# Cross-attention with normalised heads, then a fixed-point GELU feed-forward

A Trainium2 kernel in raw Bass, and a series of changes to it. Each change is traced through the code, then its result is given.

The kernel handles 4096 tokens as 32 tiles of 128, two tiles per attention step over 16 steps, and then runs the feed-forward in 8 groups of 512 tokens. Five engine queues are written separately, and counted semaphores alone order them: the sync engine loads and stores, the tensor engine transposes and multiplies into PSUM, the scalar engine does the exponentials, the GELU lookups, the rounding of the matmul sums and several copies out of PSUM, and the vector and Pool engines do most of the rest. In the feed-forward each group has two units. `hidden` fills `banks_s[u]`, `round_hidden` reads it into `hz[u]`, the vector and Pool engines interpolate GELU between two table values and round it into `act_q[u]`, and `down` accumulates both units in `bank_o`. `round_out_ff` and `f_out` then round that sum and add it to `x_all`, and `y_ready` releases both the store and the next use of `bank_o`.

## The inputs

The reference program's inputs, by name, type and shape:

~~~text
x: float32 [64, 64, 128]
ctx_1024: float32 [64, 64, 128]
L0_xattn_Wq: float32 [128, 128]
L0_xattn_bq: float32 [128]
L0_xattn_Wkv: float32 [256, 128]
L0_xattn_bkv: float32 [256]
L0_xattn_q_gamma: float32 [8]
L0_xattn_k_gamma: float32 [8]
L0_ffn_w1: float32 [128, 512]
L0_ffn_b1: float32 [512]
L0_ffn_w2: float32 [512, 128]
L0_ffn_b2: float32 [128]
~~~

## The kernel

This version passes the check below. Parts that the changes do not touch are left out, as marked.

~~~python
from contextlib import ExitStack
import numpy as np
import concourse.bass as bass
from concourse import mybir
F32 = mybir.dt.float32
F16 = mybir.dt.float16
I32 = mybir.dt.int32
ALU = mybir.AluOpType
ACT = mybir.ActivationFunctionType
AX = mybir.AxisListType
P = 128
BATCH, SEQ, DIM = 64, 64, 128
TOKENS = BATCH * SEQ
HEADS, DH = 16, 8
FF = 512
TILES = TOKENS // P
STEPS = TILES // 2
PAIRS = HEADS // 2
ROWS = 32
KT = HEADS * ROWS // P
SIDE = 2 * HEADS * ROWS
K_BASE = SIDE + ROWS
VW = 16
GT = 4
GROUPS = TILES // GT
GTOK = GT * P
CH = FF // P
UNITS = 2
UW = CH // UNITS * GTOK
SAFE_SCORE = 60.0
LOWEST_SHIFT = -60000.0
LN_EPS = 1e-5
RMS_EPS = 1.1920928955078125e-07
FIX = 256.0
ROUND = 12582912.0
SEG = 64
def xattn_ffn(nc, x_d, ctx_d, wq_d, bq_d, wkv_d, bkv_d, gq_d, gk_d, w1_d, b1_d, w2_d, b2_d, out_d):
# ... lines 38 to 42 left out
    def runs(n, count):
        return not isinstance(n, int) or 0 <= n < count
    ctx = ExitStack()
    with ctx:
        def sb(name, shape, dt=F32):
            return ctx.enter_context(nc.sbuf_tensor(name, shape, dt))
        def ps(name, shape, dt=F32):
            return ctx.enter_context(nc.psum_tensor(name, shape, dt))
# ... lines 51 to 98 left out
        def side(which):
            return parts[:, K_BASE * which:K_BASE * which + SIDE].rearrange("p (t r) -> p t r", t=2)
        def slot(which, n):
            return parts[:, K_BASE * which:K_BASE * which + SIDE].rearrange("p (g s d) -> p g s d", s=4, d=DH)[:, :, n, :]
        def both(offset, stride):
            return parts[:, offset:offset + 2 * stride].rearrange("p (w r) -> p w r", w=2)[:, :, 0:SIDE].rearrange(
                "p w (g s d) -> p w g s d", s=4, d=DH)
# ... lines 106 to 130 left out
        bank_qkT = g_hi[:, 512:1024].bitcast(F16)
        bank_o = ps("bank_o", [P, 512])
        banks_s = [ps(f"banks_s{t}", [P, 1024]) for t in range(2)]
        def bank_s(i):
            return banks_s[i // 2][:, 512 * (i % 2):512 * (i % 2 + 1)]
        names = """wqkv_loaded small_loaded ffw_loaded identity_set identity_ready consts_set consts_ready
            b_zeroed v_zeroed parts_zeroed blocks_set w_transposed w_ready setup_dve gqk_ready bqk_ready ffn_ready
            x_loaded c_loaded c_free ln_stats ln_var ln_rstd xn_centred xn_ready
            in_t in_t_copied qk_proj qk_squared ms_ready ms_logged rms_ready qk_normed q_scaled
            hi_ready shift_ready lo_ready parts_t parts_t_copied0 parts_t_copied1 scores_ready probs_ready v_proj v_evac
            pv_done outT_copied out_back den_ready attn_ready x1_ready
            bound_sq_ready g_done g_loaded g_stats g_moments g_var g_rstd g_centred g_xn g_in_t g_in_copied
            g_qk g_squared g_ms g_logged g_rms g_normed g_scaled g_high g_parts_t g_parts_copied g_scores g_max
            ln2_stats ln2_var ln2_rstd xn2_ready x2_t x2_t_copied h_first hz_first h_proj hz_ready
            seg_ready frac_ready glo_ready ghi_ready rise_ready slope_done gelu0_done gelu1_done actq0_ready actq1_ready
            actq0_used ff_proj ffr_ready y_ready y_stored""".split()
        S = {n: ctx.enter_context(nc.semaphore(n)) for n in names}
        def wait(eng, name, value):
            if not isinstance(value, int) or value > 0:
                eng.wait_ge(S[name], value)
        def wait_alone(eng, name, value):
            wait(eng, name, value)
            if not isinstance(value, int):
                eng.nop(nofuse=True)
        block = ctx.enter_context(nc.Block())
        SAFE_BITS = int(np.float32((SAFE_SCORE / DH) ** 2).view(np.int32))
        def guarded(eng, tile_stages):
            eng.wait_ge(S["bound_sq_ready"], 1)
            bits = eng.value_load(bound_sq[0:1, 0:1].bitcast(I32))
            with eng.If(bits > SAFE_BITS):
                with eng.Fori(0, TILES) as t:
                    tile_stages(t)
                eng.wait_ge(S["g_done"], TILES + 1)
        def tok(step_or_group, tile, tiles_per):
            return bass.ds((step_or_group * tiles_per + tile) * P, P)
        LOOP_FROM, LOOP_TO = 2, STEPS - 4
        @block.sync
        def _(sp):
            def load_x(s):
                wait(sp, "x_loaded", s * 16)
                sp.dma_start(x_all[:, bass.ds(s * 2 * P, 2 * P)].rearrange("p (t d) -> p t d", t=2),
                             x_tok[:, bass.ds(s * 2, 2), :]).then_inc(S["x_loaded"], 16)
            def load_c(s, par):
                wait(sp, "c_loaded", s * 16)
                wait(sp, "c_free", s * 16 if not isinstance(s, int) or s > 1 else 0)
                sp.dma_start(c_in[par][:], c_tok[:, bass.ds(s * 2, 2), :]).then_inc(S["c_loaded"], 16)
            load_x(0)
            for gg in range(2):
                for half in range(2):
                    at = B_Q + 64 * gg + 32 * half
                    sp.dma_start(b_rows[:, at:at + 32].rearrange("p (i d) -> p i d", d=DH),
                                 bq_d[64 * gg:64 * gg + 64].rearrange("(i f d) -> f i d", f=2, d=DH)[half].unsqueeze(0).to_broadcast([3, 4, DH])).then_inc(S["small_loaded"], 16)
            for dst, src in (
                             (bkv_rep[:], bkv_d.unsqueeze(0).to_broadcast([P, 2 * DIM])),
                             (gq_rep[:], gq_d.unsqueeze(0).to_broadcast([P, DH])),
                             (gk_rep[:], gk_d.unsqueeze(0).to_broadcast([P, DH]))):
                sp.dma_start(dst, src).then_inc(S["small_loaded"], 16)
            load_c(0, 0)
            load_x(1)
            load_c(1, 1)
            load_x(2)
            load_x(3)
            for dst, src in ((w1[:], w1_d), (w2[:], w2_v),
                             (b_rows[:, B_1:B_2], b1_d.unsqueeze(0).to_broadcast([3, FF])),
                             (b_rows[:, B_2:B_END], b2_d.unsqueeze(0).to_broadcast([3, DIM]))):
                sp.dma_start(dst, src).then_inc(S["ffw_loaded"], 16)
            def guard(t):
                sp.wait_ge(S["g_done"], t + 1)
                sp.dma_start(x_guard[:], x_tok[:, t, :]).then_inc(S["g_loaded"], 16)
                sp.dma_start(c_guard[:], c_tok[:, t, :]).then_inc(S["g_loaded"], 16)
            guarded(sp, guard)
            with sp.Fori(1, STEPS // 2 - 1) as j:
                load_c(2 * j, 0)
                load_x(2 * j + 2)
                load_c(2 * j + 1, 1)
                load_x(2 * j + 3)
            load_c(STEPS - 2, 0)
            load_c(STEPS - 1, 1)
            with sp.Fori(0, GROUPS) as g:
                sp.wait_ge(S["y_ready"], g + 1)
                sp.dma_start(out_tok[:, bass.ds(g * GT, GT), :],
                             x_all[:, bass.ds(g * GTOK, GTOK)].rearrange("p (t d) -> p t d", t=GT)).then_inc(S["y_stored"], 16)
            sp.wait_ge(S["y_stored"], 16 * GROUPS)
        @block.gpsimd
        def _(pool):
            g = nc.gpsimd
            g.memset(ident[:], 0.0).then_inc(S["identity_set"], 1)
            pool.wait_ge(S["identity_set"], 1)
            g.affine_select(out=ident[:], in_=ident[:], compare_op=ALU.not_equal, fill=1.0, base=0,
                            pattern=[[-1, P]], channel_multiplier=1).then_inc(S["identity_ready"], 1)
            g.memset(ln_eps[:], LN_EPS).then_inc(S["consts_set"], 1)
            g.memset(minus_half[:], -0.5).then_inc(S["consts_set"], 1)
            pool.wait_ge(S["consts_set"], 2)
            def layer_norm(out, x, mean, spread, times, n, sems, count):
                var_done, rstd_done, centred, done = (S[name] for name in sems)
                g.tensor_scalar(var_eps[:, 0:n], spread, times, LN_EPS, ALU.mult, ALU.add).then_inc(var_done, 1)
                g.tensor_tensor(out, x.rearrange("p (t d) -> p t d", t=n), mean.to_broadcast([P, n, DIM]), ALU.subtract).then_inc(centred, 1)
                pool.wait_ge(var_done, count)
                g.tensor_tensor(rstd[:, 0:n], var_eps[:, 0:n], minus_half[:, 0:n], ALU.pow).then_inc(rstd_done, 1)
                pool.wait_ge(centred, count)
                pool.wait_ge(rstd_done, count)
                g.tensor_tensor(out, out, rstd[:, 0:n].unsqueeze(2).to_broadcast([P, n, DIM]), ALU.mult).then_inc(done, 1)
            def norm_x(s):
                wait(pool, "ln_stats", s + 1)
                wait_alone(pool, "in_t", s)
                layer_norm(xn[:], x_all[:, bass.ds(s * 2 * P, 2 * P)], stats[:, :, 1:2], stats[:, :, 2], 1.0 / DIM, 2,
                           ("ln_var", "ln_rstd", "xn_centred", "xn_ready"), s + 1)
            def rstd_x2(s):
                wait(pool, "ln2_stats", s + 1)
                wait_alone(pool, "xn2_ready", 2 * s)
                g.tensor_scalar(var_eps2[:], stats2[:, :, 2], 1.0 / DIM, LN_EPS, ALU.mult, ALU.add).then_inc(S["ln2_var"], 1)
                pool.wait_ge(S["ln2_var"], s + 1)
                g.tensor_tensor(rstd2[:], var_eps2[:], minus_half[:], ALU.pow).then_inc(S["ln2_rstd"], 1)
            def scale_q(s):
                wait(pool, "qk_normed", s + 1)
                q = qk_hat[:, 0, :, :].rearrange("p t (h d) -> p (t h) d", d=DH)
                g.tensor_tensor(q, q, gqk[:, :].unsqueeze(1).to_broadcast([P, 2 * HEADS, DH]),
                                ALU.mult).then_inc(S["q_scaled"], 1)
            def lows(s):
                wait(pool, "hi_ready", s + 1)
                wait(pool, "parts_t", 2 * s)
                g.tensor_tensor(low_slot, qk_hat[:].rearrange("p w t (h d) -> p w (t h) d", d=DH), high_slots[:, :, :, 0, :],
                                ALU.subtract).then_inc(S["lo_ready"], 1)
            def residual(s):
                wait(pool, "attn_ready", s + 1)
                xs = x_all[:, bass.ds(s * 2 * P, 2 * P)]
                g.tensor_tensor(xs, xs, attn[:], ALU.add).then_inc(S["x1_ready"], 1)
            def step(s):
                if runs(s + 2, STEPS):
                    norm_x(s + 2)
                if runs(s - 2, STEPS):
                    rstd_x2(s - 2)
                if runs(s + 1, STEPS):
                    scale_q(s + 1)
                    lows(s + 1)
                if runs(s - 1, STEPS):
                    residual(s - 1)
# ... lines 268 to 270 left out
            g.memset(parts[:], 0.0).then_inc(S["parts_zeroed"], 1)
            pool.wait_ge(S["parts_zeroed"], 1)
            g.memset(slot(1, 3)[:, :, 0], 1.0).then_inc(S["parts_zeroed"], 1)
            pool.wait_ge(S["v_zeroed"], 2)
            for k in range(2):
                for half in range(2):
                    wait(pool, "blocks_set", 2 * k + half)
                    g.memset(v_blk[k][64 * half:64 * half + 64, :, :, half, DH:DH + 1].rearrange("p b q e -> p b (q e)"), 1.0).then_inc(S["blocks_set"], 1)
            pool.wait_ge(S["blocks_set"], 4)
            pool.wait_ge(S["gqk_ready"], 1)
            def guard(t):
                wait_alone(pool, "g_moments", t + 1)
                layer_norm(xn_guard[:], x_guard[:], moments[:, :, 0:1], moments[:, :, 1], 1.0, 1, ("g_var", "g_rstd", "g_centred", "g_xn"), t + 1)
            guarded(pool, guard)
            for s in range(-1, LOOP_FROM):
                step(s)
            with pool.Fori(LOOP_FROM // 2, LOOP_TO // 2) as j:
                step(2 * j)
                step(2 * j + 1)
            for s in range(LOOP_TO, STEPS - 1):
                step(s)
            def f_interpolate(gr, u):
                n = UNITS * gr + u
                wait(pool, "slope_done", n + 1)
                if gr + 1 < GROUPS:
                    wait(pool, "frac_ready", n + UNITS + 1)
                g.tensor_tensor(y_raw[u][:], g_lo[n % 3][:], y_raw[u][:], ALU.add).then_inc(S[f"gelu{u}_done"], 1)
            step(STEPS - 1)
            rstd_x2(STEPS - 2)
            residual(STEPS - 1)
            rstd_x2(STEPS - 1)
            for gr in range(GROUPS - 1):
                f_interpolate(gr, 0)
                f_interpolate(gr, 1)
            f_interpolate(GROUPS - 1, 0)
        @block.scalar
        def _(act):
            a = nc.scalar
            for dst, src in ((wq_raw[:], wq_d), (wkv_raw[:], wkv_v)):
                act.dma_start(dst, src).then_inc(S["wqkv_loaded"], 16)
            a.preload_act_table_set("natural_log_exp_and_others")
            def copy_in(s):
                wait(act, "in_t", s + 1)
                wait(act, "v_proj", s)
                a.activation(xcT[:].rearrange("p a t n -> p (a t n)"), bank_in[:], ACT.Copy).then_inc(S["in_t_copied"], 1)
            def square(s):
                wait(act, "qk_proj", s + 1)
                wait(act, "ms_ready", s)
                a.activation(qk_sq[:].rearrange("p t q d -> p (t q d)"), bank_qk, ACT.Square).then_inc(S["qk_squared"], 1)
            def rms(s):
                wait(act, "ms_ready", s + 1)
                a.activation(ms_ln[:], ms[:], ACT.Ln, bias=rms_eps[:], scale=1.0 / DH).then_inc(S["ms_logged"], 1)
                wait(act, "ms_logged", s + 1)
                wait(act, "qk_normed", s)
                a.activation(rms_inv[:], ms_ln[:], ACT.Exp, scale=-0.5).then_inc(S["rms_ready"], 1)
            def copy_parts(s):
                wait(act, "parts_t", 2 * s + 1)
                wait(act, "scores_ready", 4 * s)
                a.activation(partsT[0][:].rearrange("p q k n -> p (q k n)"), bank_qkT, ACT.Copy).then_inc(S["parts_t_copied0"], 1)
            def copy_outT(s):
                wait(act, "pv_done", s + 1)
                wait(act, "out_back", s)
                a.activation(outT[:].rearrange("p t g n -> p (t g n)"), bank_o[:], ACT.Copy).then_inc(S["outT_copied"], 1)
            def exps(s, i):
                wait(act, "scores_ready", 4 * s + i + 1)
                wait(act, "pv_done", s)
                a.activation(probs[i][:].rearrange("p t g n -> p (t g n)"), bank_s(i), ACT.Exp).then_inc(S["probs_ready"], 1)
            def step(s):
                if runs(s + 1, STEPS):
                    square(s + 1)
                if runs(s, STEPS):
                    copy_parts(s)
                if runs(s + 1, STEPS):
                    rms(s + 1)
                if runs(s - 1, STEPS):
                    copy_outT(s - 1)
                if runs(s + 2, STEPS):
                    copy_in(s + 2)
                if runs(s, STEPS):
                    for i in range(4):
                        exps(s, i)
# ... lines 352 to 371 left out
            def copy_x2(gr):
                wait(act, "x2_t", gr + 1)
                wait(act, "h_proj", UNITS * (gr - 1))
                a.activation(x2T[gr % 2][:], bank_in[:], ACT.Copy).then_inc(S["x2_t_copied"], 1)
            def round_hidden(gr, u):
                n = UNITS * gr + u
                wait(act, "h_proj", n + 1)
                wait(act, "frac_ready", n - 1)
                a.activation(hz[u][:], banks_s[u][:], ACT.Identity, bias=round_c[:]).then_inc(S["hz_ready"], 1)
            def gelu_low(gr, u):
                n = UNITS * gr + u
                wait(act, "seg_ready", n + 1)
                if n >= 3:
                    wait(act, f"gelu{(n - 3) % 2}_done", (n - 3) // 2 + 1)
                a.activation(g_lo[n % 3][:], seg0[u][:], ACT.Gelu, bias=gelu_lo[:], scale=1.0 / FIX).then_inc(S["glo_ready"], 1)
            def gelu_high(gr, u):
                n = UNITS * gr + u
                wait(act, "slope_done", n)
                if n == 0:
                    act.wait_ge(S["hz_first"], 1)
                    act.wait_ge(S["parts_t_copied1"], STEPS)
                a.activation(g_hi[:], seg0[u][:], ACT.Gelu, bias=gelu_hi[:], scale=1.0 / FIX).then_inc(S["ghi_ready"], 1)
            def round_out_ff(gr):
                wait(act, "ff_proj", gr + 1)
                a.activation(bank_o[:], bank_o[:], ACT.Identity, bias=round_out[:]).then_inc(S["ffr_ready"], 1)
            def unit(stage, n):
                if n < UNITS * GROUPS:
                    stage(n // UNITS, n % UNITS)
            def group(gr):
                n = UNITS * gr
                unit(gelu_high, n + 1)
                unit(gelu_low, n + 2)
                unit(round_hidden, n + 3)
                if gr >= 1:
                    round_out_ff(gr - 1)
                unit(gelu_high, n + 2)
                unit(gelu_low, n + 3)
                unit(round_hidden, n + 4)
                if gr + 3 < GROUPS:
                    copy_x2(gr + 3)
            def round_first(c):
                act.wait_ge(S[("h_first", "h_proj")[c]], 1)
                a.activation(hz[0][:, GTOK * c:GTOK * (c + 1)], (bank_qk, bank_in[:])[c], ACT.Identity,
                             bias=round_c[:]).then_inc(S[("hz_first", "hz_ready")[c]], 1)
            last = STEPS - 1
            step(last - 1)
# ... lines 418 to 420 left out
            round_first(0)
            for i in range(4):
                exps(last, i)
            round_first(1)
            copy_outT(last)
            a.preload_act_table(ACT.Gelu)
            copy_x2(1)
            round_hidden(0, 1)
            gelu_low(0, 0)
            gelu_high(0, 0)
            copy_x2(2)
            gelu_low(0, 1)
            round_hidden(1, 0)
            for gr in range(GROUPS):
                group(gr)
            round_out_ff(GROUPS - 1)
        @block.vector
        def _(dve):
            v = nc.vector
            for dst, value in ((rms_eps, RMS_EPS), (round_c, ROUND), (round_out, ROUND / FIX),
                               (gelu_lo, -ROUND / FIX), (gelu_hi, (SEG - ROUND) / FIX)):
                v.memset(dst[:], value).then_inc(S["setup_dve"], 1)
            v.memset(b_parts[:], 0.0).then_inc(S["b_zeroed"], 1)
            for k in range(2):
                v.memset(v_blk[k][:, :, :, :, :].rearrange("p b q h e -> p (b q h e)"), 0.0).then_inc(S["v_zeroed"], 1)
            v.memset(minus_max[:], 0.0).then_inc(S["g_done"], 1)
            def by_token(s):
                return x_all[:, bass.ds(s * 2 * P, 2 * P)].rearrange("p (t d) -> p d t", t=2)
            def ln_statistics(s):
                wait(dve, "x_loaded", (s + 1) * 16)
                wait(dve, "xn_ready", s)
                v.bn_stats(stats[:].rearrange("p t e -> p (t e)"), by_token(s)).then_inc(S["ln_stats"], 1)
            def ln2_statistics(s):
                wait(dve, "x1_ready", s + 1)
                wait(dve, "xn2_ready", 2 * s)
                v.bn_stats(stats2[:].rearrange("p t e -> p (t e)"), by_token(s)).then_inc(S["ln2_stats"], 1)
            def norm_x2(s):
                wait(dve, "ln2_rstd", s + 1)
                for t in range(2):
                    v.tensor_scalar(xn2_all[:, tok(s, t, 2)], x_all[:, tok(s, t, 2)], stats2[:, t, 1:2], rstd2[:, t:t + 1],
                                    ALU.subtract, ALU.mult).then_inc(S["xn2_ready"], 1)
            def mean_square(s):
                wait(dve, "qk_squared", s + 1)
                wait(dve, "ms_logged", s)
                v.tensor_reduce(ms[:], qk_sq[:].rearrange("p w t (h d) -> p (w t h) d", d=DH), AX.X, ALU.add).then_inc(S["ms_ready"], 1)
            def normalise(s):
                wait(dve, "rms_ready", s + 1)
                wait(dve, "lo_ready", s)
                wait(dve, "hi_ready", s)
                v.tensor_tensor(qk_hat[:].rearrange("p w t (h d) -> p (w t h) d", d=DH),
                                bank_qk.rearrange("p (e d) -> p e d", d=DH),
                                rms_inv[:].unsqueeze(2).to_broadcast([P, 4 * HEADS, DH]), ALU.mult).then_inc(S["qk_normed"], 1)
            def highs(s):
                if isinstance(s, int) and s == 0:
                    dve.wait_ge(S["parts_zeroed"], 2)
                wait(dve, "q_scaled", s + 1)
                wait(dve, "parts_t", 2 * s)
                hat = qk_hat[:].rearrange("p w t (h d) -> p w (t h) d", d=DH)
                v.tensor_copy(high_slots, hat.unsqueeze(3).to_broadcast([P, 2, 2 * HEADS, 2, DH])).then_inc(S["hi_ready"], 1)
                v.tensor_copy(slot(0, 3)[:, :, 0].rearrange("p (t k i) -> p t k i", t=2, i=4),
                              minus_max[:, bass.ds(s * 2 * HEADS, 2 * HEADS)].rearrange("p (t i k) -> p t k i", t=2, i=4)).then_inc(S["shift_ready"], 1)
            def copy_parts(s):
                wait(dve, "parts_t", 2 * s + 2)
                wait(dve, "scores_ready", 4 * s)
                v.tensor_copy(partsT[1][:].rearrange("p q k n -> p (q k n)"), bank_qkT).then_inc(S["parts_t_copied1"], 1)
            def bias_v(s, par):
                wait(dve, "v_proj", s + 1)
                wait(dve, "pv_done", s - 1)
                for half in range(2):
                    rows = slice(64 * half, 64 * half + 64)
                    v.tensor_tensor(v_blk[par][rows, :, :, half, 0:DH],
                                    bank_in[rows, 0:4 * 64].rearrange("p (b q d) -> p b q d", b=4, d=DH),
                                    bv_rep[rows, :, :, :].rearrange("p i g d -> p (i g) d").unsqueeze(1).to_broadcast([64, 4, PAIRS, DH]),
                                    ALU.add).then_inc(S["v_evac"], 1)
            def heads_out(s):
                wait(dve, "out_back", s + 1)
                wait(dve, "x1_ready", s)
                o = bank_o[:].rearrange("p (c e) -> p c e", e=VW)
                v.reciprocal(den_inv[:], o[:, :, DH]).then_inc(S["den_ready"], 1)
                wait(dve, "den_ready", s + 1)
                v.tensor_tensor(attn[:].rearrange("p (c d) -> p c d", d=DH), o[:, :, 0:DH],
                                den_inv[:].unsqueeze(2).to_broadcast([P, 2 * HEADS, DH]), ALU.mult).then_inc(S["attn_ready"], 1)
            def step(s, par):
                if runs(s + 1, STEPS):
                    mean_square(s + 1)
                if runs(s - 2, STEPS):
                    ln2_statistics(s - 2)
                if runs(s + 1, STEPS):
                    bias_v(s + 1, 1 - par)
                    normalise(s + 1)
                if runs(s, STEPS):
                    copy_parts(s)
                if runs(s + 1, STEPS):
                    highs(s + 1)
                if runs(s - 1, STEPS):
                    heads_out(s - 1)
                if runs(s - 2, STEPS):
                    norm_x2(s - 2)
                if runs(s + 3, STEPS):
                    ln_statistics(s + 3)
            step(-3, 1)
            dve.wait_ge(S["w_transposed"], 1)
            for gg in range(2):
                v.tensor_copy(wqT[:].rearrange("p (g f i d) -> p g i f d", g=2, f=2, d=DH)[:, gg],
                              bank_qk[:, 64 * gg:64 * gg + 64].rearrange("p (i f d) -> p i f d", f=2, d=DH)).then_inc(S["w_ready"], 1)
            for gg in range(2):
                kvT = bank_qk[:, DIM + DIM * gg:2 * DIM + DIM * gg].rearrange("p (h d e) -> p h d e", d=DH, e=2)
                for half in range(2):
                    v.tensor_copy(wkT[:, 8 * gg + 4 * half:8 * gg + 4 * half + 4, :], kvT[:, half::2, :, 0]).then_inc(S["w_ready"], 1)
                    v.tensor_copy(wvT[:, half, :, gg, :], kvT[:, half::2, :, 1]).then_inc(S["w_ready"], 1)
            done = 5
            def setup(instruction, then=True):
                nonlocal done
                instruction.then_inc(S["setup_dve"], 1)
                done += 1
                if then:
                    dve.wait_ge(S["setup_dve"], done)
            def bias_parts(cols, stage, ready):
                if stage == 0:
                    setup(v.tensor_copy(b_hi[:, cols], b_rows[:, cols]))
# ... lines 541 to 547 left out
                else:
                    v.scalar_tensor_tensor(b_parts[0:3, cols], b_rest[:, cols], ident[0:3, 2:3], b_pick[:, cols],
                                           ALU.mult, ALU.add).then_inc(S[ready], 1)
            dve.wait_ge(S["small_loaded"], 16 * 7)
            dve.wait_ge(S["identity_ready"], 1)
# ... lines 553 to 570 left out
            def guard(t):
# ... lines 572 to 575 left out
                dve.wait_ge(S["g_squared"], t + 1)
                v.tensor_reduce(ms[:, 0:2 * HEADS], qk_sq[:, 0, :, :].rearrange("p q (h d) -> p (q h) d", d=DH), AX.X, ALU.add).then_inc(S["g_ms"], 1)
                dve.wait_ge(S["g_rms"], t + 1)
                hat = qk_hat[:, 0, :, :].rearrange("p t (h d) -> p (t h) d", d=DH)
# ... lines 580 to 598 left out
            def ffn_weights():
                dve.wait_ge(S["ffw_loaded"], 16 * 4)
                v.tensor_scalar(w1[:], w1[:], FIX, None, ALU.mult).then_inc(S["ffn_ready"], 1)
                setup(v.tensor_scalar(b_rows[:, B_1:B_2], b_rows[:, B_1:B_2], FIX, None, ALU.mult))
            step(-2, 0)
# ... lines 604 to 616 left out
            def f_segment(gr, u):
                n = UNITS * gr + u
                wait(dve, "hz_ready", n + 1)
                wait(dve, "ghi_ready", n - 1)
                wait(dve, "glo_ready", n - 1)
                v.tensor_scalar(seg0[u][:].bitcast(I32), hz[u][:].bitcast(I32), -SEG, None, ALU.bitwise_and).then_inc(S["seg_ready"], 1)
            def f_fraction(gr, u):
                n = UNITS * gr + u
                wait(dve, "slope_done", n - 1)
                v.tensor_scalar(frac[u][:], hz[u][:].bitcast(I32), SEG - 1, None, ALU.bitwise_and).then_inc(S["frac_ready"], 1)
            def f_rise(gr, u):
                n = UNITS * gr + u
                wait(dve, "ghi_ready", n + 1)
                wait(dve, "glo_ready", n + 1)
                v.tensor_tensor(g_hi[:], g_hi[:], g_lo[n % 3][:], ALU.subtract).then_inc(S["rise_ready"], 1)
            def f_slope(gr, u):
                n = UNITS * gr + u
                wait(dve, "rise_ready", n + 1)
                wait(dve, "frac_ready", n + 1)
                wait(dve, f"actq{u}_ready", gr)
                v.scalar_tensor_tensor(y_raw[u][:], g_hi[:], 1.0 / SEG, frac[u][:], ALU.mult, ALU.mult).then_inc(S["slope_done"], 1)
            def f_round(gr, u):
                wait(dve, f"gelu{u}_done", gr + 1)
                wait(dve, ("actq0_used", "ff_proj")[u], gr)
                v.tensor_scalar(act_q[u][:].rearrange("p c n -> p (c n)"), y_raw[u][:], ROUND / FIX, ROUND / FIX, ALU.add, ALU.subtract).then_inc(S[f"actq{u}_ready"], 1)
            def f_out(gr):
                wait(dve, "ffr_ready", gr + 1)
                xs = x_all[:, gr * GTOK:(gr + 1) * GTOK]
                v.scalar_tensor_tensor(xs, bank_o[:], ROUND / FIX, xs, ALU.subtract, ALU.add).then_inc(S["y_ready"], 1)
            def group(gr):
                f_rise(gr, 0)
                f_slope(gr, 0)
                if gr >= 1:
                    f_round(gr - 1, 1)
                if gr + 1 < GROUPS:
                    f_segment(gr + 1, 0)
                    f_fraction(gr + 1, 0)
                if gr == 0:
                    norm_x2(STEPS - 1)
                f_rise(gr, 1)
                f_slope(gr, 1)
                if gr >= 1:
                    f_out(gr - 1)
                f_round(gr, 0)
                if gr + 1 < GROUPS:
                    f_segment(gr + 1, 1)
                    f_fraction(gr + 1, 1)
            ln2_statistics(STEPS - 2)
            norm_x2(STEPS - 2)
            f_segment(0, 0)
            f_fraction(0, 0)
            heads_out(STEPS - 1)
            f_segment(0, 1)
            f_fraction(0, 1)
            ln2_statistics(STEPS - 1)
            for gr in range(GROUPS):
                group(gr)
            last = GROUPS - 1
            dve.wait_ge(S["slope_done"], UNITS * GROUPS)
            v.tensor_tensor(y_raw[1][:], g_lo[(UNITS * GROUPS - 1) % 3][:], y_raw[1][:], ALU.add).then_inc(S["gelu1_done"], 1)
            f_round(last, 1)
            f_out(last)
        @block.tensor
        def _(pe):
            t_ = nc.tensor
            pe.wait_ge(S["wqkv_loaded"], 16 * 2)
            pe.wait_ge(S["identity_ready"], 1)
            t_.transpose(bank_qk[:, 0:DIM], wq_raw[:], ident[:])
            for c in range(2):
                last = t_.transpose(bank_qk[:, DIM * (c + 1):DIM * (c + 2)], wkv_raw[:, c, :], ident[:])
            last.then_inc(S["w_transposed"], 1)
            def bias(bank, b0, width, times):
                t_.matmul(bank.rearrange("p (t d) -> p t d", t=times), ones16[:],
                          b_parts[:, b0:b0 + width].unsqueeze(1).to_broadcast([P, times, width]), start=True, stop=False)
            def transpose_in(s, par):
                wait(pe, "c_loaded", (s + 1) * 16)
                wait(pe, "v_evac", 2 * s)
                for t in range(2):
                    last = t_.transpose(bank_in[:, P * (2 + t):P * (3 + t)], c_in[par][:, t, :], ident[:])
                last.then_inc(S["c_free"], 32 if isinstance(s, int) and s == 0 else 16)
                wait(pe, "xn_ready", s + 1)
                for t in range(2):
                    last = t_.transpose(bank_in[:, P * t:P * t + P], xn[:, t, :], ident[:])
                last.then_inc(S["in_t"], 1)
# ... lines 701 to 722 left out
                    wait(pe, "hi_ready", s + 1)
                    wait(pe, "shift_ready", s + 1)
                    wait(pe, "lo_ready", s + 1)
                if t == 0:
                    wait(pe, "parts_t_copied1", s)
                else:
                    wait(pe, "parts_t_copied0", s + 1)
                for which in range(2):
                    rows = side(which)[:, t, :]
                    for k in range(KT):
                        c0 = (which * KT + k) * P
                        last = t_.transpose(bank_qkT[:, c0:c0 + P], rows[:, P * k:P * k + P], ident16[:])
                last.then_inc(S["parts_t"], 1)
            def scores(s, t):
                wait(pe, ("parts_t_copied0", "parts_t_copied1")[t], s + 1)
                for i in range(4):
                    if t == 0:
                        wait(pe, "probs_ready", 4 * s + i - 3)
                    rg = slice(ROWS * i, ROWS * i + ROWS)
                    for k in range(KT):
                        half, gg = k % 2, k // 2
                        for b in range(2):
                            cols, c0 = slice(64 * b, 64 * b + 64), (2 * t + gg) * P + 64 * b
                            last = t_.matmul(bank_s(i)[64 * half:64 * half + 64, c0:c0 + 64],
                                             partsT[t][rg, 1, k, cols], partsT[t][rg, 0, k, cols],
                                             start=True, stop=True, tile_position=(ROWS * i, 64 * half))
                    if t == 1:
                        last.then_inc(S["scores_ready"], 1)
            def times_v(s, t, par):
                if t == 0:
                    wait(pe, "probs_ready", 4 * s + 4)
                    wait(pe, "v_evac", 2 * s + 2)
                    wait(pe, "attn_ready", s)
# ... lines 756 to 765 left out
            def out_back(s):
                wait(pe, "outT_copied", s + 1)
                for a in range(4):
                    last = t_.transpose(bank_o[:, P * a:P * a + P], outT[:, a // 2, a % 2, :], ident[:])
                last.then_inc(S["out_back"], 1)
            def step(s, par):
                if runs(s + 1, STEPS):
                    project_v(s + 1)
                if runs(s, STEPS):
                    transpose_parts(s, 0)
                if runs(s - 1, STEPS):
                    times_v(s - 1, 0, 1 - par)
                    times_v(s - 1, 1, 1 - par)
                if runs(s, STEPS):
                    transpose_parts(s, 1)
                    scores(s, 0)
                if runs(s + 2, STEPS):
                    transpose_in(s + 2, par)
                if runs(s, STEPS):
                    scores(s, 1)
                if runs(s - 1, STEPS):
                    out_back(s - 1)
                if runs(s + 2, STEPS):
                    project_qk(s + 2)
            pe.wait_ge(S["w_ready"], 10)
            pe.wait_ge(S["consts_ready"], 2)
            def guard(t):
                pe.wait_ge(S["g_xn"], t + 1)
                t_.transpose(bank_in[:, 0:P], xn_guard[:, 0, :], ident[:])
                t_.transpose(bank_in[:, P:2 * P], c_guard[:], ident[:]).then_inc(S["g_in_t"], 1)
                pe.wait_ge(S["bqk_ready"], 1)
                bias(bank_qk[:, 0:2 * DIM], B_Q, 2 * DIM, 1)
                pe.wait_ge(S["g_in_copied"], t + 1)
                t_.matmul(bank_qk[:, 0:DIM], xcT[:, 0, 0, :], wqT[:], start=False, stop=False)
                t_.matmul(bank_qk[:, DIM:2 * DIM], xcT[:, 1, 0, :], wkT[:].rearrange("p h d -> p (h d)"),
                          start=False, stop=True).then_inc(S["g_qk"], 1)
                pe.wait_ge(S["g_high"], 2 * t + 2)
                for which in range(2):
# ... lines 804 to 828 left out
            def transpose_x2(gr):
                wait(pe, "xn2_ready", GT * (gr + 1))
                wait(pe, "x2_t_copied", gr)
                for t in range(GT):
                    last = t_.transpose(bank_in[:, P * t:P * t + P], xn2_all[:, (GT * gr + t) * P:(GT * gr + t + 1) * P], ident[:])
                last.then_inc(S["x2_t"], 1)
            ones_row = ones16[:, 0:1].to_broadcast([P, GTOK])
            def hidden(gr, u):
                n = UNITS * gr + u
                wait(pe, "x2_t_copied", gr + 1)
                wait(pe, "hz_ready", n - 1)
                for c in range(CH // UNITS):
                    f0 = P * (CH // UNITS * u + c)
                    out = banks_s[u][:, GTOK * c:GTOK * (c + 1)]
                    t_.matmul(out, b_parts[:, B_1 + f0:B_1 + f0 + P], ones_row[:], start=True, stop=False)
                    last = t_.matmul(out, w1[:, f0:f0 + P], x2T[gr % 2][:], start=False, stop=True)
                last.then_inc(S["h_proj"], 1)
            def down(gr, u):
                if u == 0:
                    if gr == 0:
                        pe.wait_ge(S["attn_ready"], STEPS)
                    wait(pe, "y_ready", gr)
                wait(pe, f"actq{u}_ready", gr + 1)
                if u == 0:
                    bias(bank_o[:], B_2, DIM, GT)
                for t in range(GT):
                    out = bank_o[:, DIM * t:DIM * t + DIM]
                    for c in range(CH // UNITS):
                        last = t_.matmul(out, act_q[u][:, c, P * t:P * t + P], w2[:, CH // UNITS * u + c, :],
                                         start=False, stop=(u == UNITS - 1 and t == GT - 1 and c == CH // UNITS - 1))
                last.then_inc(S[("actq0_used", "ff_proj")[u]], 1)
            def group(gr):
                if gr >= 1:
                    down(gr - 1, 1)
                if gr + 2 < GROUPS:
                    hidden(gr + 2, 0)
                if gr + 3 < GROUPS:
                    transpose_x2(gr + 3)
                down(gr, 0)
                if gr + 2 < GROUPS:
                    hidden(gr + 2, 1)
            def hidden_first(c):
                out = (bank_qk, bank_in[:])[c]
                t_.matmul(out, b_parts[:, B_1 + P * c:B_1 + P * c + P], ones_row[:], start=True, stop=False)
                t_.matmul(out, w1[:, P * c:P * c + P], x2T[0][:], start=False, stop=True).then_inc(S[("h_first", "h_proj")[c]], 1)
            last_step = STEPS - 1
            pe.wait_ge(S["v_evac"], 2 * STEPS)
# ... lines 876 to 883 left out
            hidden_first(0)
            scores(last_step, 0)
            scores(last_step, 1)
            hidden_first(1)
            out_back(last_step - 1)
            for t in range(2):
                times_v(last_step, t, 1)
            pe.wait_ge(S["probs_ready"], 4 * STEPS)
            hidden(0, 1)
            pe.wait_ge(S["hz_ready"], 1)
            transpose_x2(1)
            out_back(last_step)
            hidden(1, 0)
            hidden(1, 1)
            transpose_x2(2)
            for gr in range(GROUPS):
                group(gr)
            down(GROUPS - 1, 1)
_INS = ['x', 'ctx_1024', 'L0_xattn_Wq', 'L0_xattn_bq', 'L0_xattn_Wkv', 'L0_xattn_bkv', 'L0_xattn_q_gamma',
        'L0_xattn_k_gamma', 'L0_ffn_w1', 'L0_ffn_b1', 'L0_ffn_w2', 'L0_ffn_b2']
_OUTS = [((BATCH, SEQ, DIM), 'float32')]
def kernel(**inputs):
    import numpy as _np
    import concourse.bacc as _bacc
    from concourse import mybir as _mybir
    from concourse.bass_utils import run_bass_kernel_spmd as _run
    nc = _bacc.Bacc("TRN2", target_bir_lowering=False, num_devices=1)
    arrays, args = {}, []
    for name in _INS:
        a = _np.ascontiguousarray(inputs[name])
        arrays[f"in_{name}_dram"] = a
        args.append(nc.dram_tensor(f"in_{name}_dram", a.shape, _mybir.dt.from_np(a.dtype), kind="ExternalInput").ap())
    for i, (shape, dtype) in enumerate(_OUTS):
        dt = _mybir.dt.from_np(_np.dtype(dtype))
        args.append(nc.dram_tensor(f"out_{i}_dram", shape, dt, kind="ExternalOutput").ap())
# ... lines 919 to 922 left out
~~~

## The check

Each version is built for the chip and then run in the instruction-level simulator with its race detector on. The run must end, and the outputs must be finite and agree with the reference within bounds. A version can fail by a data race (a PSUM bank conflict among them), a semaphore race, a deadlock, NaN or inf, wrong values, a read of memory that it has not written, or a refusal by the build. The simulator fills memory that was never written with NaN and refuses most reads of bytes that still belong to an earlier tile.

## Change 1, to the kernel above

~~~diff
--- before.py
+++ after.py
@@ -508,12 +508,12 @@
                 if runs(s + 1, STEPS):
                     bias_v(s + 1, 1 - par)
                     normalise(s + 1)
+                if runs(s - 1, STEPS):
+                    heads_out(s - 1)
                 if runs(s, STEPS):
                     copy_parts(s)
                 if runs(s + 1, STEPS):
                     highs(s + 1)
-                if runs(s - 1, STEPS):
-                    heads_out(s - 1)
                 if runs(s - 2, STEPS):
                     norm_x2(s - 2)
                 if runs(s + 3, STEPS):
@@ -735,9 +735,8 @@
                 last.then_inc(S["parts_t"], 1)
             def scores(s, t):
                 wait(pe, ("parts_t_copied0", "parts_t_copied1")[t], s + 1)
+                wait(pe, "probs_ready", 2 * s + t - 1)
                 for i in range(4):
-                    if t == 0:
-                        wait(pe, "probs_ready", 4 * s + i - 3)
                     rg = slice(ROWS * i, ROWS * i + ROWS)
                     for k in range(KT):
                         half, gg = k % 2, k // 2
~~~

The change moves `heads_out(s - 1)` ahead of `copy_parts(s)` in the vector engine's `step`, and replaces the per-bank `probs_ready` wait in `scores` by one wait per call. Two things are to be checked: whether `out_back` can reach the count `heads_out` awaits before that step's `copy_parts` has run, and whether `exps` has read each bank of `banks_s` before `scores` overwrites it.

In the vector engine's `step(1)`, `heads_out(0)` now precedes `copy_parts(1)`, and it opens with `wait(dve, "out_back", s + 1)`, a count of 1. The first increment is the last transpose of `out_back(0)`, which the tensor engine issues in its own `step(1)` after `scores(1, 1)`. `scores(1, 1)` waits for `parts_t_copied1` >= 2. `copy_parts(0)` gave 1, because in step 0 `runs(s - 1, STEPS)` is false and no `heads_out` stood ahead of it. The second increment is `copy_parts(1)`, now queued behind `heads_out(0)`. The vector engine waits with `out_back` at 0 and the tensor engine with `parts_t_copied1` at 1; each waits for the other.

At that step the new line asks `probs_ready` for 1 in `scores(1, 0)` and for 2 in `scores(1, 1)`, while `exps(0, i)` reads four banks. `times_v(0, 0, ...)` stands earlier in the same `step`, though, and its `wait(pe, "probs_ready", 4 * s + 4)` asks for 4. All four banks have been read, so the weaker wait does no harm there. The circle over `out_back` stops both queues in step 1.

Verdict: it deadlocks.

Result: the version deadlocked.

~~~text
DeadlockException: Deadlock detected!
simulate(): machine quiescent with 7 timeline(s) still parked — deadlock:
  Core 0: DVE waits for PE, PE waits for DVE.
  The program has branches, so an instruction said to be still to come may never run.
  Core 0: DVE is stuck at I-1159 (Reciprocal, kernel.py:499): out_back (Sem146) is 0 and must be >= 1. PE I-2101 (Matmult, kernel.py:768) would add 1, but comes 36 instructions after I-2064, where PE is stuck; 7 more instructions would add to it.
  Core 0: PE is stuck at I-2064 (EventSemaphore, just before kernel.py:745): parts_t_copied1 (Sem139) is 1 and must be >= 2. DVE I-1164 (TensorCopy, kernel.py:485) would add 1, but comes 3 instructions after I-1159, where DVE is stuck; 6 more instructions would add to it.
[cut]
~~~

## Change 2, to the kernel above

~~~diff
--- before.py
+++ after.py
@@ -143,7 +143,7 @@
             g_qk g_squared g_ms g_logged g_rms g_normed g_scaled g_high g_parts_t g_parts_copied g_scores g_max
             ln2_stats ln2_var ln2_rstd xn2_ready x2_t x2_t_copied h_first hz_first h_proj hz_ready
             seg_ready frac_ready glo_ready ghi_ready rise_ready slope_done gelu0_done gelu1_done actq0_ready actq1_ready
-            actq0_used ff_proj ffr_ready y_ready y_stored""".split()
+            actq0_used ff_proj ffr_ready y_ready y_stored tail_sum tail_act tail_proj tail_rounded tail_ready""".split()
         S = {n: ctx.enter_context(nc.semaphore(n)) for n in names}
         def wait(eng, name, value):
             if not isinstance(value, int) or value > 0:
@@ -206,11 +206,16 @@
                 load_x(2 * j + 3)
             load_c(STEPS - 2, 0)
             load_c(STEPS - 1, 1)
-            with sp.Fori(0, GROUPS) as g:
+            with sp.Fori(0, GROUPS - 1) as g:
                 sp.wait_ge(S["y_ready"], g + 1)
                 sp.dma_start(out_tok[:, bass.ds(g * GT, GT), :],
                              x_all[:, bass.ds(g * GTOK, GTOK)].rearrange("p (t d) -> p t d", t=GT)).then_inc(S["y_stored"], 16)
-            sp.wait_ge(S["y_stored"], 16 * GROUPS)
+            t0 = TILES - GT
+            sp.wait_ge(S["tail_ready"], 1)
+            sp.dma_start(out_tok[:, t0:t0 + 2, :], x_all[:, P * t0:P * (t0 + 2)].rearrange("p (t d) -> p t d", t=2)).then_inc(S["y_stored"], 16)
+            sp.wait_ge(S["tail_ready"], 2)
+            sp.dma_start(out_tok[:, t0 + 2:t0 + 4, :], x_all[:, P * (t0 + 2):P * (t0 + 4)].rearrange("p (t d) -> p t d", t=2)).then_inc(S["y_stored"], 16)
+            sp.wait_ge(S["y_stored"], 16 * (GROUPS + 1))
         @block.gpsimd
         def _(pool):
             g = nc.gpsimd
@@ -294,6 +299,8 @@
                 wait(pool, "slope_done", n + 1)
                 if gr + 1 < GROUPS:
                     wait(pool, "frac_ready", n + UNITS + 1)
+                else:
+                    wait(pool, "actq1_ready", gr)
                 g.tensor_tensor(y_raw[u][:], g_lo[n % 3][:], y_raw[u][:], ALU.add).then_inc(S[f"gelu{u}_done"], 1)
             step(STEPS - 1)
             rstd_x2(STEPS - 2)
@@ -433,7 +440,10 @@
             round_hidden(1, 0)
             for gr in range(GROUPS):
                 group(gr)
-            round_out_ff(GROUPS - 1)
+            for half in range(2):
+                act.wait_ge(S["tail_proj"], half + 1)
+                y = banks_s[0][:, GTOK * half:GTOK * half + 2 * DIM]
+                a.activation(y, y, ACT.Identity, bias=round_out[:]).then_inc(S["tail_rounded"], 1)
         @block.vector
         def _(dve):
             v = nc.vector
@@ -672,10 +682,21 @@
             for gr in range(GROUPS):
                 group(gr)
             last = GROUPS - 1
+            lo = g_lo[(UNITS * GROUPS - 1) % 3]
             dve.wait_ge(S["slope_done"], UNITS * GROUPS)
-            v.tensor_tensor(y_raw[1][:], g_lo[(UNITS * GROUPS - 1) % 3][:], y_raw[1][:], ALU.add).then_inc(S["gelu1_done"], 1)
-            f_round(last, 1)
-            f_out(last)
+            dve.wait_ge(S["ff_proj"], last)
+            for c in range(2):
+                cols = slice(GTOK * c, GTOK * c + GTOK)
+                v.tensor_tensor(y_raw[1][:, cols], lo[:, cols], y_raw[1][:, cols], ALU.add).then_inc(S["tail_sum"], 1)
+            for c in range(2):
+                dve.wait_ge(S["tail_sum"], c + 1)
+                v.tensor_scalar(act_q[1][:, c, :], y_raw[1][:, GTOK * c:GTOK * c + GTOK], ROUND / FIX, ROUND / FIX,
+                                ALU.add, ALU.subtract).then_inc(S["tail_act"], 1)
+            for half in range(2):
+                dve.wait_ge(S["tail_rounded"], half + 1)
+                xs = x_all[:, last * GTOK + 2 * DIM * half:last * GTOK + 2 * DIM * half + 2 * DIM]
+                v.scalar_tensor_tensor(xs, banks_s[0][:, GTOK * half:GTOK * half + 2 * DIM], ROUND / FIX, xs,
+                                       ALU.subtract, ALU.add).then_inc(S["tail_ready"], 1)
         @block.tensor
         def _(pe):
             t_ = nc.tensor
@@ -896,9 +917,27 @@
             hidden(1, 0)
             hidden(1, 1)
             transpose_x2(2)
-            for gr in range(GROUPS):
+            for gr in range(GROUPS - 1):
                 group(gr)
-            down(GROUPS - 1, 1)
+            down(GROUPS - 2, 1)
+            last = GROUPS - 1
+            pe.wait_ge(S["hz_ready"], UNITS * GROUPS)
+            for half in range(2):
+                bias(banks_s[0][:, GTOK * half:GTOK * half + 2 * DIM], B_2, DIM, 2)
+            def out_tile(t):
+                c0 = GTOK * (t // 2) + DIM * (t % 2)
+                return banks_s[0][:, c0:c0 + DIM]
+            pe.wait_ge(S["actq0_ready"], GROUPS)
+            for t in range(GT):
+                for c in range(2):
+                    t_.matmul(out_tile(t), act_q[0][:, c, P * t:P * t + P], w2[:, c, :], start=False, stop=False)
+            for c in range(2):
+                pe.wait_ge(S["tail_act"], c + 1)
+                for t in range(GT):
+                    product = t_.matmul(out_tile(t), act_q[1][:, c, P * t:P * t + P], w2[:, 2 + c, :],
+                                        start=False, stop=(c == 1 and t % 2 == 1))
+                    if c == 1 and t % 2 == 1:
+                        product.then_inc(S["tail_proj"], 1)
 _INS = ['x', 'ctx_1024', 'L0_xattn_Wq', 'L0_xattn_bq', 'L0_xattn_Wkv', 'L0_xattn_bkv', 'L0_xattn_q_gamma',
         'L0_xattn_k_gamma', 'L0_ffn_w1', 'L0_ffn_b1', 'L0_ffn_w2', 'L0_ffn_b2']
 _OUTS = [((BATCH, SEQ, DIM), 'float32')]
~~~

The change computes the last group's output in two halves in `banks_s[0]` instead of `bank_o`, with `tail_` semaphores and two separate stores. Two things are to be checked: whether the `hz_ready` wait ensures that `banks_s[0]` has been read for the last time before `bias` writes it, and whether the `ff_proj` wait keeps `act_q[1]` intact until the previous group's `down` has read it.

`hz_ready` is incremented by `round_first(1)`, `round_hidden(0, 1)`, `round_hidden(1, 0)`, and by `unit(round_hidden, ...)` for n = 3 to 15: 1 + 2 + 13 = 16. `pe.wait_ge(S["hz_ready"], UNITS * GROUPS)` asks for all 16. The last `hidden` data in `banks_s[0]` is read by `round_hidden(7, 0)`, n = 14, which is among them. `bias` therefore overwrites only columns already read.

`ff_proj` is incremented by `down(gr, 1)`: gr = 0 to 5 in groups 1 to 6, then `down(GROUPS - 2, 1)`, seven in all. The vector engine waits for `last` = 7 before its tail writes `act_q[1]`. The Trainium skill, page "TensorE: Matmul & The Clock Gate", has matmuls completing in program order, so count 7 covers every read by `down(6, 1)`. That call needs `actq1_ready` 7, given earlier by `f_round(6, 1)`, so no circle forms.

The halves start at columns 0 and 512, separate 2 KiB banks, and `tail_proj`, `tail_rounded` and `tail_ready` each reach 2. Stores number 7 + 2 = 9, matching `16 * (GROUPS + 1)` = 144.

Verdict: it passes the check.

Result: the version passed the check.

## Change 3, on top of change 2

~~~diff
--- before.py
+++ after.py
@@ -299,8 +299,6 @@
                 wait(pool, "slope_done", n + 1)
                 if gr + 1 < GROUPS:
                     wait(pool, "frac_ready", n + UNITS + 1)
-                else:
-                    wait(pool, "actq1_ready", gr)
                 g.tensor_tensor(y_raw[u][:], g_lo[n % 3][:], y_raw[u][:], ALU.add).then_inc(S[f"gelu{u}_done"], 1)
             step(STEPS - 1)
             rstd_x2(STEPS - 2)
@@ -665,7 +663,7 @@
                     norm_x2(STEPS - 1)
                 f_rise(gr, 1)
                 f_slope(gr, 1)
-                if gr >= 1:
+                if 1 <= gr < GROUPS - 1:
                     f_out(gr - 1)
                 f_round(gr, 0)
                 if gr + 1 < GROUPS:
@@ -692,6 +690,7 @@
                 dve.wait_ge(S["tail_sum"], c + 1)
                 v.tensor_scalar(act_q[1][:, c, :], y_raw[1][:, GTOK * c:GTOK * c + GTOK], ROUND / FIX, ROUND / FIX,
                                 ALU.add, ALU.subtract).then_inc(S["tail_act"], 1)
+            f_out(last - 1)
             for half in range(2):
                 dve.wait_ge(S["tail_rounded"], half + 1)
                 xs = x_all[:, last * GTOK + 2 * DIM * half:last * GTOK + 2 * DIM * half + 2 * DIM]
~~~

The change removes the `actq1_ready` wait from the last `f_interpolate` and moves `f_out(last - 1)` from the vector engine's last `group` to after the `tail_act` instructions. Two things are to be checked: whether `slope_done` alone orders that `f_interpolate` after the writes of `y_raw[0]` and `g_lo` it reads, and whether nothing ahead of the moved `f_out` depends on its `y_ready` increment.

The last `f_interpolate` has n = 14 and waits for `slope_done` >= 15. The increment for n = 15 cannot stand in for the fifteenth: `f_rise(7, 1)` needs `ghi_ready` 16, and `gelu_high` for n = 15 itself waits for `slope_done` >= 15. So count 15 means `f_slope(7, 0)` has written `y_raw[0]`. That instruction waited for `rise_ready` >= 15, and `f_rise(7, 0)` for `glo_ready` >= 15, which is `gelu_low` with n = 14 writing `g_lo[2]`. No later unit rewrites either buffer, n = 17 being past the end. `slope_done` alone orders both reads.

`f_out(last - 1)` gives the seventh `y_ready`. The tensor engine's highest wait on it is in `down(6, 0)`, for 6, given by `f_out(5)` in `group(6)`. Only the seventh store trip asks for 7, and no engine's compute waits for a store. The tail instructions ahead wait on `slope_done`, `ff_proj` and `tail_sum` only.

The moved call waits for `ffr_ready` >= 7 from `round_out_ff(6)`, and the last group accumulates in `banks_s[0]`, so `bank_o` still holds group 6.

Verdict: it passes the check.

Result: the version passed the check.

## Change 4, on top of change 3

~~~diff
--- before.py
+++ after.py
@@ -206,7 +206,7 @@
                 load_x(2 * j + 3)
             load_c(STEPS - 2, 0)
             load_c(STEPS - 1, 1)
-            with sp.Fori(0, GROUPS - 1) as g:
+            with sp.Fori(0, GROUPS) as g:
                 sp.wait_ge(S["y_ready"], g + 1)
                 sp.dma_start(out_tok[:, bass.ds(g * GT, GT), :],
                              x_all[:, bass.ds(g * GTOK, GTOK)].rearrange("p (t d) -> p t d", t=GT)).then_inc(S["y_stored"], 16)
@@ -299,6 +299,8 @@
                 wait(pool, "slope_done", n + 1)
                 if gr + 1 < GROUPS:
                     wait(pool, "frac_ready", n + UNITS + 1)
+                else:
+                    wait(pool, "actq1_ready", gr)
                 g.tensor_tensor(y_raw[u][:], g_lo[n % 3][:], y_raw[u][:], ALU.add).then_inc(S[f"gelu{u}_done"], 1)
             step(STEPS - 1)
             rstd_x2(STEPS - 2)
~~~

The change runs the sync engine's store loop for `GROUPS` iterations ahead of the two tail stores, and makes the last `f_interpolate` wait on `actq1_ready`. Two things are to be checked: whether `f_round` can bring `actq1_ready` to `GROUPS - 1` without needing that `f_interpolate`, and whether `f_out` increments `y_ready` often enough for every iteration of the store loop.

The seventh `actq1_ready` increment is `f_round(6, 1)` in the vector engine's `group(7)`. It waits for `gelu1_done` >= 7, from `f_interpolate(6, 1)` earlier on Pool's queue, and for `ff_proj` >= 6, from `down(5, 1)`. Ahead of it, `f_slope(7, 0)` needs `actq0_ready` >= 7, which `f_round(6, 0)` gave after `f_interpolate(6, 0)`. The last `f_interpolate` supplies only the eighth `gelu0_done`, awaited later by `f_round(7, 0)`. The added wait is met.

`with sp.Fori(0, GROUPS) as g:` makes 8 trips, and trip g = 7 waits for `y_ready` >= 8. In the version it starts from, `f_out` runs for gr - 1 = 0 to 5 inside `group` and once more as `f_out(last - 1)`: 7 increments. The last group's halves increment `tail_ready` instead. No instruction adds the eighth, so the sync engine parks there while every other engine finishes its work.

A second fault lies behind it: ten stores would give 160, so the final `y_stored` wait for 144 could pass before every store had landed. The sync engine never gets that far, and the kernel cannot end.

Verdict: it deadlocks.

Result: the version deadlocked.

~~~text
DeadlockException: Deadlock detected!
simulate(): machine quiescent with 5 timeline(s) still parked — deadlock:
  The program has branches, so an instruction said to be still to come may never run.
  Core 0: SP is stuck at I-3442 (FusedRegOps, just before kernel.py:211): y_ready (Sem196) is 7 and must be >= 8. Everything found on this core that adds to it has run; DVE I-1738 (TensorScalarPtr, kernel.py:655) is the last in program order.
  Core 0: PL is stuck at I-3429 (EventSemaphore, just after kernel.py:304): barrier_Pool_Activation_PE_DVE_SP_gather (Sem96) is 3 and must be >= 4. SP I-3426 (Drain, just after kernel.py:217) would add 1, but comes 7 instructions after I-3442, where SP is stuck.
[cut]
~~~

## Change 5, on top of change 2

~~~diff
--- before.py
+++ after.py
@@ -695,7 +695,7 @@
             for half in range(2):
                 dve.wait_ge(S["tail_rounded"], half + 1)
                 xs = x_all[:, last * GTOK + 2 * DIM * half:last * GTOK + 2 * DIM * half + 2 * DIM]
-                v.scalar_tensor_tensor(xs, banks_s[0][:, GTOK * half:GTOK * half + 2 * DIM], ROUND / FIX, xs,
+                v.scalar_tensor_tensor(xs, banks_s[0][:, 2 * DIM * half:2 * DIM * half + 2 * DIM], ROUND / FIX, xs,
                                        ALU.subtract, ALU.add).then_inc(S["tail_ready"], 1)
         @block.tensor
         def _(pe):
~~~

The change makes the vector engine's final `scalar_tensor_tensor` read `banks_s[0]` at a column offset of `2 * DIM * half` instead of `GTOK * half`. Two things are to be checked: whether the columns read for each half are those that `out_tile` accumulated and the scalar engine rounded, and whether the `tail_rounded` wait keeps each read apart from other engines' accesses to the same bank.

For half 0 both offsets are 0. For half 1 the vector engine now reads columns 256 to 511, while `out_tile(2)` and `out_tile(3)` accumulate at 512 and 640 and the scalar engine rounds `GTOK * half`, columns 512 to 767. Columns 256 to 511 were last written by `hidden(7, 0)` with c = 0. `bias` with `start=True` covers columns 0 to 255 of that bank, and the Trainium skill, page "PSUM — Partial Sum Buffer", says such a matmul clears bits and leaves unwritten data in place. So the read finds 256-fold pre-activations, to which `round_out` was never added. The instruction still subtracts `ROUND / FIX` = 49152, and that lands in `x_all` for the last two tiles.

`tail_rounded` >= 2 follows both scalar roundings, and the second of those followed `tail_proj` >= 2, the tensor engine's last product. Nothing else touches the first bank when half 1 is read. For half 0, count 1 leaves the scalar engine in the second bank only. The reads are ordered and the bytes were written, so nothing stops the run; the last 256 tokens come out near -49152.

Verdict: it gives wrong values.

Result: the version gave wrong values.

~~~text
output 0 (64, 64, 128): relative error 1.186e+04 (under 2e-2 is asked for); farthest at (60, 48, 29): -49736.45703125 for 1.3102833032608032
~~~

## Change 6, on top of change 2

~~~diff
--- before.py
+++ after.py
@@ -930,7 +930,7 @@
             pe.wait_ge(S["actq0_ready"], GROUPS)
             for t in range(GT):
                 for c in range(2):
-                    t_.matmul(out_tile(t), act_q[0][:, c, P * t:P * t + P], w2[:, c, :], start=False, stop=False)
+                    t_.matmul(banks_s[0][:, DIM * t:DIM * t + DIM], act_q[0][:, c, P * t:P * t + P], w2[:, c, :], start=False, stop=False)
             for c in range(2):
                 pe.wait_ge(S["tail_act"], c + 1)
                 for t in range(GT):
~~~

The change writes the last group's `act_q[0]` products to `banks_s[0]` at columns `DIM * t` instead of through `out_tile(t)`. Two things are to be checked: whether the `act_q[0]` and `act_q[1]` products of each tile accumulate in the same columns, and whether every column these `start=False` matmuls write already holds the `bias` rows for its tile.

`out_tile(t)` starts at columns 0, 128, 512 and 640 for t = 0 to 3, while `DIM * t` gives 0, 128, 256 and 384. Tiles 0 and 1 agree. For tiles 2 and 3 the `act_q[0]` products go to columns 256 to 511, and the `act_q[1]` products still go through `out_tile` to 512 to 767. The two halves of the hidden sum never meet. The scalar engine and the final `scalar_tensor_tensor` read `GTOK * half` onward for 256 columns, so for half 1 they see the bias plus the `act_q[1]` part alone.

`bias` fills columns 0 to 255 and 512 to 767, so columns 256 to 511 hold no bias. Its `start=True` in the first bank cleared the written-bits of the whole 2 KiB bank, as the Trainium skill's page "PSUM — Partial Sum Buffer" describes. There the c = 0 product overwrites what `hidden(7, 0)` left and c = 1 adds to it. No later line reads those columns.

Every wait is as in the version it starts from, and every column read is finite. The last two tiles simply lack half of their feed-forward sum.

Verdict: it gives wrong values.

Result: the version gave wrong values.

~~~text
output 0 (64, 64, 128): relative error 3.523e-02 (under 2e-2 is asked for); farthest at (62, 12, 99): -0.20130175352096558 for 0.3768235146999359
~~~
